# A change to a kernel

A Trainium2 kernel in raw Bass. Each change is traced through the code before it is run; then its result is given, and at the end why.

## The inputs

The reference program's inputs, by name, type and shape:

~~~text
x: float32 [8, 512, 512]
ctx_1024: float32 [8, 77, 512]
L0_ffn_w1: float32 [2048, 512]
L0_ffn_b1: float32 [2048]
L0_ffn_w2: float32 [512, 2048]
L0_ffn_b2: float32 [512]
~~~

## The kernel

This version passes the check below.

~~~python
import concourse.bass as bass
from concourse import mybir
from concourse.alu_op_type import AluOpType as ALU
from contextlib import ExitStack
ACT = mybir.ActivationFunctionType
AX = mybir.AxisListType.X
F32 = mybir.dt.float32
BF16 = mybir.dt.bfloat16
P = 128
B, S, D = 8, 512, 512
T = 77
FF = 2048
Q = S // P
K = D // P
NF = FF // P
NT = B * Q
BIG = 1.0e30
EPS_LN = 1.0e-5
EPS_Q = 1.0e-8
MAGIC = 12582912.0
TWO23 = 8388608.0
C = P // B
CW = S // C + 1
SK = T + C - 1
RW = CW + 1
LAST = S - 1 - (C - 1) * CW
PAD = C * CW
DIAG = 40.0
OUT = 128.0
def constants(np):
    p = np.arange(P)
    c = RW - np.arange(RW, dtype=np.float32)
    step = np.eye(P) + np.where((p[:, None] // C == p[None, :] // C) & (p[:, None] == p[None, :] + 1), 1 / OUT, 0)
    first = np.where(p % C == 0, 0, BIG)
    begin = np.where(p % C == C - 1, RW - 1 - LAST, 0)
    return {
        "identity": np.eye(P, dtype=np.float32),
        "walk_step": step.astype(np.float32),
        "codes": np.broadcast_to(np.concatenate([c, c + DIAG]), (P, 2 * RW)).astype(np.float32).copy(),
        "ends": np.stack([first, begin], 1).astype(np.float32),
    }
WB = 8
RECIP_BITS = float(0x7EF311C3)
I32 = mybir.dt.int32
def build(nc, x, ctx_in, w1, b1, w2, b2, identity, walk_step, codes_in, ends_in, out):
    with ExitStack() as stack:
        def sb(name, shape, dt=F32):
            return stack.enter_context(nc.sbuf_tensor(name, shape, dt))
        def sem(name):
            return stack.enter_context(nc.semaphore(name))
        big = sb("big", [P, 4 * NF * S])
        xq_store = sb("xq_store", [P, NF * S])
        w1q_store = sb("w1q_store", [P, 2 * Q * S])
        w2q_store = sb("w2q_store", [P, 2 * Q * S])
        ctx_rows = sb("ctx_rows", [P, B, D])
        ybuf = sb("ybuf", [P, 4, 512])
        ident = sb("ident", [P, P])
        identb = sb("identb", [P, P], BF16)
        walk = sb("walk", [P, P], BF16)
        codes = sb("codes", [P, 2 * RW])
        ends = sb("ends", [P, 2])
        stats = sb("stats", [P, 2, Q, 6])
        mv = sb("mv", [P, 2, Q, 2])
        small = sb("small", [P, 2, 7, Q])
        aa = sb("aa", [P, B])
        tiny = sb("tiny", [P, 1])
        magic = sb("magic", [P, 1])
        walked = sb("walked", [P, SK], BF16)
        wcodes = sb("wcodes", [P, 4, SK], BF16)
        span = sb("span", [P, 2, P])
        rmax = sb("rmax", [P, 2, Q])
        part = sb("part", [P, 8])
        ymax = sb("ymax", [P, NT + 4])
        wsc = sb("wsc", [P, 3, 20])
        bcol = sb("bcol", [P, NF + K])
        aff = sb("aff", [P, 6, NF])
        qrow = sb("qrow", [1, 8])
        qsc = sb("qsc", [P, 2, 2])
        onesr = sb("onesr", [1, P])
        hmax = sb("hmax", [P, B * 4 + 3])
        x2_dram = nc.dram_tensor("x2_dram", (B, P, Q, D), F32, kind="Internal").ap()
        h_dram = nc.dram_tensor("h_dram", (4, P, NF * S), F32, kind="Internal").ap()
        cost_dram = nc.dram_tensor("cost_dram", (B, C * (SK + 1) * CW), F32, kind="Internal").ap()
        s2_dram = nc.dram_tensor("s2_dram", (K, P), F32, kind="Internal").ap()
        b2_dram = nc.dram_tensor("b2_dram", (K, P), F32, kind="Internal").ap()
        half = 2 * NF * S
        X = big[:, 0:half].rearrange("p (b q d) -> p b q d", b=B, q=Q)
        Y2T = big[:, half:2 * half].rearrange("p (b k s) -> p b k s", b=B, k=K)
        H = big[:, :].rearrange("p (n f s) -> p n f s", n=4, f=NF)
        o = half
        R = big[:, o:o + (SK + 2) * RW]
        o += (SK + 2) * RW
        M = big[:, o:o + SK * RW]
        o += SK * RW
        COST = big[:, o:o + SK * CW]
        o += SK * CW
        L = big[:, o:o + SK * RW]
        o += SK * RW
        F = big[:, o:o + SK * RW]
        o += SK * RW
        assert o <= 2 * half
        ctxT = F[:, 0:K * B * T].rearrange("p (k n) -> p k n", k=K)
        dist = [z[:, 0:4 * PAD].rearrange("p (n s) -> p n s", n=4) for z in (R, M)]
        bbw = R[:, 4 * PAD:4 * PAD + 2 * Q * T].rearrange("p (n q i) -> p n q i", n=2, q=Q)
        tail = big[:, 2 * half - 2048:2 * half]
        spans = [tail[0:T, 264 * n:264 * n + 264].bitcast(BF16) for n in range(2)]
        path = [tail[0:T, 528 + 264 * n:792 + 264 * n].bitcast(BF16) for n in range(2)]
        HI, MID, LO = [xq_store[0:T, 2048 * n:2048 * n + 2048].bitcast(BF16).rearrange("p (b d) -> p b d", b=B)
                       for n in range(3)]
        RAW = xq_store[:, :].rearrange("p (n s) -> p n s", n=NF)
        XQ = xq_store[:, :].bitcast(BF16).rearrange("p (b k s) -> p b k s", b=B, k=K)
        HQ = xq_store[:, :].bitcast(BF16).rearrange("p (n f s) -> p n f s", n=2, f=NF)
        Y = w1q_store[:, :].rearrange("p (n q d) -> p n q d", n=2, q=Q)
        YT = w2q_store[:, :].rearrange("p (n k s) -> p n k s", n=2, k=K)
        W1 = w1q_store[:, :].bitcast(BF16).rearrange("p (k f) -> p k f", k=K)
        W2 = w2q_store[:, :].bitcast(BF16).rearrange("p (f d) -> p f d", f=NF)
        XB = w1q_store[:, :].rearrange("p (n q d) -> p n q d", n=2, q=Q)
        s2row = ctx_rows[:, 0, :]
        b2row = ctx_rows[:, 1, :]
        wqb = ybuf[:, :, :].rearrange("p n s -> p (n s)").bitcast(BF16).rearrange("p (n s) -> p n s", n=8)
        bank = [stack.enter_context(nc.psum_tensor(f"bank{n}", [P, 512], F32)) for n in range(8)]
        s_dve = sem("s_dve")
        s_way = sem("s_way")
        s_w2m = sem("s_w2m")
        s_small = sem("s_small")
        s_stat = sem("s_stat")
        s_aa = sem("s_aa")
        s_sq = sem("s_sq")
        s_e = sem("s_e")
        s_const = sem("s_const")
        s_ctx = sem("s_ctx")
        s_x = [sem(f"s_xin{b}") for b in range(B)]
        s_raw = [sem(f"s_raw{n}") for n in range(3)]
        s_zero = sem("s_zero")
        s_gz = sem("s_gz")
        s_gw = [sem(f"s_gw{n}") for n in range(2)]
        s_cost = sem("s_cost")
        s_tiny = sem("s_tiny")
        s_wmax = sem("s_wmax")
        s_ctp = sem("s_ctp")
        s_ctc = sem("s_ctc")
        s_var = sem("s_var")
        s_sd = sem("s_sd")
        s_y = sem("s_y")
        s_ytp = sem("s_ytp")
        s_ytc = sem("s_ytc")
        s_bb = sem("s_bb")
        s_d = sem("s_d")
        s_d2 = sem("s_d2")
        s_s0 = sem("s_s0")
        s_rc = sem("s_rc")
        s_c = sem("s_c")
        s_v = sem("s_v")
        s_wt = sem("s_wt")
        s_wq = sem("s_wq")
        s_wtp = sem("s_wtp")
        s_wtc = sem("s_wtc")
        s_dp = sem("s_dp")
        s_look = sem("s_look")
        s_step = sem("s_step")
        s_dsk = sem("s_dsk")
        s_dskp = sem("s_dskp")
        s_ab = sem("s_ab")
        s_path = sem("s_path")
        s_ex = sem("s_ex")
        s_hi = sem("s_hi")
        s_r1 = sem("s_r1")
        s_mid = sem("s_mid")
        s_lo = sem("s_lo")
        s_x2 = sem("s_x2")
        s_nb = sem("s_nb")
        s_y2 = sem("s_y2")
        s_y2p = sem("s_y2p")
        s_y2c = sem("s_y2c")
        s_spill = sem("s_spill")
        s_mx = sem("s_mx")
        s_mxp = sem("s_mxp")
        s_qr = sem("s_qr")
        s_qb = sem("s_qb")
        s_qs = sem("s_qs")
        s_xt = sem("s_xt")
        s_xg = sem("s_xg")
        s_xq = sem("s_xq")
        s_aff = sem("s_aff")
        s_l1 = sem("s_l1")
        s_h = sem("s_h")
        s_hm = sem("s_hm")
        s_hsp = [sem(f"s_hsp{n}") for n in range(4)]
        s_hre = [sem(f"s_hre{n}") for n in range(4)]
        s_ht = sem("s_ht")
        s_hq = sem("s_hq")
        s_xb = [sem(f"s_xb{n}") for n in range(2)]
        s_xbb = sem("s_xbb")
        s_l2 = sem("s_l2")
        s_o = sem("s_o")
        s_sum = sem("s_sum")
        s_out = [sem(f"s_out{n}") for n in range(2)]
        s_s2w = sem("s_s2w")
        s_s2r = sem("s_s2r")
        s_b1 = sem("s_b1")
        s_rows = sem("s_rows")
        s_b2w = sem("s_b2w")
        s_b2r = sem("s_b2r")
        block = stack.enter_context(nc.Block())
        x_v = x.rearrange("b (q p) d -> b p q d", p=P)
        out_v = out.rearrange("b (q p) d -> b p q d", p=P)
        w1_v = w1.rearrange("(n p) d -> p n d", p=P)
        w2_v = w2.rearrange("(n p) (h f) -> p n h f", p=P, h=4)
        order = [4, 5, 6, 7, 0, 1, 2, 3]
        @block.sync
        def _(sp):
            sp.dma_start(X[:, 0, :, :], x_v[0]).then_inc(s_x[0], 16)
            for dst, src in ((ident[:, :], identity), (ybuf[:, 0, 0:P], walk_step), (codes[:, :], codes_in),
                             (ends[:, :], ends_in)):
                sp.dma_start(dst, src).then_inc(s_const, 16)
            sp.dma_start(ctx_rows[0:T, :, :], ctx_in.rearrange("b i d -> i b d")).then_inc(s_ctx, 16)
            for b in range(1, 3):
                sp.dma_start(X[:, b, :, :], x_v[b]).then_inc(s_x[b], 16)
            for n in range(2):
                sp.dma_start(RAW[:, 8 * n:8 * n + 8, :], w1_v[:, 8 * n:8 * n + 8, :]).then_inc(s_raw[n], 16)
                sp.dma_start(X[:, 3 + n, :, :], x_v[3 + n]).then_inc(s_x[3 + n], 16)
            for b in range(5, B):
                sp.dma_start(X[:, b, :, :], x_v[b]).then_inc(s_x[b], 16)
            with nc.allow_non_contiguous_dma(reason="2048 words, off the critical path"):
                sp.dma_start(bcol[:, 0:NF], b1.rearrange("(n p) -> p n", p=P)).then_inc(s_b1, 16)
                sp.dma_start(bcol[:, NF:NF + K], b2.rearrange("(n p) -> p n", p=P)).then_inc(s_b1, 16)
            sp.wait_ge(s_zero, 1)
            for b in range(B):
                sp.dma_start(cost_dram[b, 0:C * SK * CW].rearrange("(c t) -> c t", c=C),
                             COST[C * b:C * b + C, :]).then_inc(s_gz, 16)
            sp.dma_start(cost_dram[:, C * SK * CW:].rearrange("b (o n) -> (b o) n", o=1),
                         COST[0:B, 0:C * CW]).then_inc(s_gz, 16)
            sp.wait_ge(s_gz, 16 * (B + 1))
            def read_costs(b):
                sp.wait_ge(s_gw[b % 2], 16 * (b // 2 + 1))
                sp.dma_start(COST[C * b:C * b + C, :],
                             cost_dram[b, 0:C * SK * CW].rearrange("(c t) -> c t", c=C)).then_inc(s_cost, 16)
            for b in range(B):
                sp.wait_ge(s_c, b + 1)
                skewed = cost_dram[b].rearrange("(c z) -> c z", c=C)[:, 0:T * CW]
                sp.dma_start(skewed.rearrange("c (i j) -> i c j", j=CW),
                             dist[b % 2][0:T, 3, :].rearrange("i (c j) -> i c j", j=CW)).then_inc(s_gw[b % 2], 16)
                if b >= 1:
                    read_costs(b - 1)
            read_costs(B - 1)
            sp.wait_ge(s_wq, NF)
            sp.dma_start(RAW.rearrange("p (n h) s -> p n h s", n=4), w2_v).then_inc(s_raw[2], 16)
            for b in range(B):
                sp.wait_ge(s_x2, (b + 1) * Q)
                sp.dma_start(x2_dram[b], X[:, b, :, :]).then_inc(s_spill, 16)
            sp.wait_ge(s_s2w, 16)
            sp.wait_ge(s_lo, B)
            sp.dma_start(s2row, s2_dram.rearrange("n (o p) -> o (n p)", o=1).broadcast_to([P, D])).then_inc(s_s2r, 16)
            for n in range(4):
                for g in range(4):
                    sp.wait_ge(s_h, n * NF + 4 * g + 4)
                    sp.dma_start(h_dram[n, :, g * 2048:g * 2048 + 2048],
                                 H[:, n, 4 * g:4 * g + 4, :]).then_inc(s_hsp[n], 16)
            for i in range(B):
                if i == 0:
                    sp.wait_ge(s_spill, 16 * B)
                    sp.wait_ge(s_l1, B * NF)
                if i >= 2:
                    sp.wait_ge(s_out[i % 2], 16 * (i // 2))
                sp.dma_start(XB[:, i % 2, :, :], x2_dram[order[i]]).then_inc(s_xb[i % 2], 16)
                if i == 0:
                    sp.wait_ge(s_rows, 1)
                    with nc.allow_non_contiguous_dma(reason="512 words"):
                        sp.dma_start(b2_dram.rearrange("n p -> p n"), aff[:, 1, 0:K]).then_inc(s_b2w, 16)
                    sp.wait_ge(s_b2w, 16)
                    sp.dma_start(b2row, b2_dram.rearrange("n (o p) -> o (n p)", o=1)
                                 .broadcast_to([P, D])).then_inc(s_b2r, 16)
                if i < 4:
                    for g in range(4):
                        sp.wait_ge(s_hq, 4 * i + g + 4)
                        if g == 0:
                            sp.wait_ge(s_hsp[i], 64)
                        sp.dma_start(H[:, i, 4 * g:4 * g + 4, :],
                                     h_dram[i, :, g * 2048:g * 2048 + 2048]).then_inc(s_hre[i], 16)
                if i >= 1:
                    sp.wait_ge(s_sum, Q * i)
                    sp.dma_start(out_v[order[i - 1]], XB[:, (i - 1) % 2, :, :]).then_inc(s_out[(i - 1) % 2], 16)
            for q in range(Q):
                sp.wait_ge(s_sum, Q * (B - 1) + q + 1)
                sp.dma_start(out_v[order[B - 1]][:, q, :], XB[:, (B - 1) % 2, q, :]).then_inc(s_out[(B - 1) % 2], 16)
            sp.wait_ge(s_out[0], 16 * B // 2)
            sp.wait_ge(s_out[1], 16 * (B // 2 - 1 + Q))
        @block.gpsimd
        def _(pool):
            g = nc.gpsimd
            g.memset(COST, 0.0).then_inc(s_zero, 1)
            g.memset(tiny[:, :], 1e-30).then_inc(s_tiny, 1)
            g.memset(onesr[:, :], 1.0).then_inc(s_tiny, 1)
            g.memset(magic[:, :], MAGIC).then_inc(s_tiny, 1)
            for n in range(2):
                g.memset(dist[n][0:T, 3, S:PAD], BIG).then_inc(s_tiny, 1)
            pool.wait_ge(s_const, 64)
            g.tensor_copy(identb[:, :], ident[:, :]).then_inc(s_tiny, 1)
            g.tensor_copy(walk[:, :], ybuf[:, 0, 0:P]).then_inc(s_tiny, 1)
            pool.wait_ge(s_tiny, 7)
            for b in range(B):
                t = dist[b % 2][0:T]
                pool.wait_ge(s_sq, b + 1)
                g.tensor_tensor(t[:, 2, 0:S], t[:, 0, 0:S], t[:, 2, 0:S], ALU.subtract).then_inc(s_v, 1)
                pool.wait_ge(s_v, b + 1)
                pool.wait_ge(s_rc, b + 1)
                g.tensor_tensor(t[:, 2, 0:S], t[:, 2, 0:S], t[:, 3, 0:S], ALU.mult).then_inc(s_e, 1)
            for n in range(2 * NF):
                pool.wait_ge(s_wt, n + 1)
                if n >= 8:
                    pool.wait_ge(s_wtp, n - 7)
                g.tensor_scalar(wqb[:, n % 8, :], RAW[:, n % NF, :], -MAGIC, 1.0, ALU.add,
                                ALU.mult).then_inc(s_wq, 1)
                if n == NF + 7:
                    for b in range(B):
                        pool.wait_ge(s_hi, b + 1)
                        g.tensor_tensor(ctx_rows[0:T, b, :], ctx_rows[0:T, b, :], HI[:, b, :],
                                        ALU.subtract).then_inc(s_r1, 1)
            for b in range(B):
                pool.wait_ge(s_mid, b + 1)
                g.tensor_tensor(LO[:, b, :], ctx_rows[0:T, b, :], MID[:, b, :], ALU.subtract).then_inc(s_lo, 1)
            for b in range(B):
                pool.wait_ge(s_ab, b + 1)
                if b >= 2:
                    pool.wait_ge(s_ex, Q * (b - 1))
                g.tensor_tensor(path[b % 2], spans[0], spans[1], ALU.mult).then_inc(s_path, 1)
            pool.wait_ge(s_qs, 1)
            for b in range(1, B, 2):
                pool.wait_ge(s_y2c, (b + 1) * K)
                for k in range(K):
                    ins = g.tensor_scalar(Y2T[:, b, k, :], Y2T[:, b, k, :], qsc[:, 0, 1:2], MAGIC, ALU.mult, ALU.add)
                ins.then_inc(s_xg, 1)
            pool.wait_ge(s_b2r, 16)
            for i in range(B):
                pool.wait_ge(s_xb[i % 2], 16 * (i // 2 + 1))
                for q in range(Q):
                    g.tensor_tensor(XB[:, i % 2, q, :], XB[:, i % 2, q, :], b2row, ALU.add).then_inc(s_xbb, 1)
                for q in range(Q):
                    n = i * Q + q
                    pool.wait_ge(s_xbb, n + 1)
                    pool.wait_ge(s_o, n + 1)
                    g.tensor_tensor(XB[:, i % 2, q, :], XB[:, i % 2, q, :], ybuf[:, q, :], ALU.add).then_inc(s_sum, 1)
        @block.scalar
        def _(act):
            a = nc.scalar
            ID = ACT.Identity
            for n in range(2 * K):
                act.wait_ge(s_ctp, n + 1)
                k, h = n // 2, n % 2
                a.activation(ctxT[:, k, 4 * T * h:4 * T * h + 4 * T], bank[n % 4][:, 0:4 * T], ID).then_inc(s_ctc, 1)
            def root(n, wait):
                act.wait_ge(s_var, wait)
                a.activation(small[:, n % 2, 1, :], small[:, n % 2, 0, :], ACT.Sqrt).then_inc(s_sd, 1)
            def costs(b):
                t = dist[b % 2][0:T]
                act.wait_ge(s_d, b + 1)
                if b >= 2:
                    act.wait_ge(s_c, b - 1)
                a.activation(t[:, 0, 0:S], bank[4 + b % 2][0:T, :], ACT.Relu, bias=aa[0:T, b:b + 1],
                             scale=-2.0).then_inc(s_d2, 1)
                act.wait_ge(s_d2, b + 1)
                a.activation(t[:, 1, 0:S], t[:, 0, 0:S], ACT.Sqrt, bias=tiny[0:T, :]).then_inc(s_s0, 1)
                act.wait_ge(s_s0, b + 1)
                a.activation(t[:, 2, 0:S], t[:, 1, 0:S], ACT.Square).then_inc(s_sq, 1)
            act.wait_ge(s_tiny, 7)
            root(0, 1)
            for b in range(B):
                if b >= 2:
                    act.wait_ge(s_aa, b - 1)
                a.activation(ybuf[0:T, 1 + b % 2, :], ctx_rows[0:T, b, :], ACT.Square,
                             accum_out=aa[0:T, b:b + 1]).then_inc(s_aa, 1)
            act.wait_ge(s_aa, B)
            root(1, 2)
            for b in range(B):
                if b >= 2:
                    act.wait_ge(s_d, b - 1)
                for k in range(K):
                    act.wait_ge(s_ytp, b * K + k + 1)
                    a.activation(YT[:, b % 2, k, :], bank[k][:, :], ID).then_inc(s_ytc, 1)
                if b >= 1:
                    costs(b - 1)
                if b + 2 < B:
                    root(b, b + 3)
            costs(B - 1)
            for n in range(2 * NF + 2):
                if n < 2 * NF:
                    if n == 0:
                        act.wait_ge(s_wmax, 1)
                    if n >= NF and n % 4 == 0:
                        act.wait_ge(s_wmax, 2 + (n - NF) // 4)
                    col = n if n < NF else NF + (n - NF) // 4
                    a.activation(RAW[:, n % NF, :], RAW[:, n % NF, :], ID, bias=magic[:, :],
                                 scale=wsc[:, 2, col:col + 1]).then_inc(s_wt, 1)
                m = n - 2
                if m >= 0:
                    act.wait_ge(s_wtp, m + 1)
                    src = bank[m % 2][:, 0:256].bitcast(BF16).rearrange("p (k f) -> p k f", k=4)
                    if m < NF:
                        dst = W1[:, :, m * P:m * P + P]
                    else:
                        dt_, h = (m - NF) // 4, (m - NF) % 4
                        dst = W2[:, 4 * h:4 * h + 4, dt_ * P:dt_ * P + P]
                    a.activation(dst, src, ID).then_inc(s_wtc, 1)
                if n == NF + 4:
                    act.wait_ge(s_wq, NF + 4)
                    for b in range(B):
                        a.activation(HI[:, b, :], ctx_rows[0:T, b, :], ID).then_inc(s_hi, 1)
                if n == NF + 8:
                    act.wait_ge(s_wq, NF + 8)
                    for b in range(B):
                        act.wait_ge(s_r1, b + 1)
                        a.activation(MID[:, b, :], ctx_rows[0:T, b, :], ID).then_inc(s_mid, 1)
            with nc.allow_non_contiguous_dma(reason="512 words, off the critical path"):
                act.dma_start(s2_dram.rearrange("n p -> p n"), wsc[:, 1, NF:NF + 4]).then_inc(s_s2w, 16)
            def tokens_up(b):
                a.activation(Y2T[:, b, :, :], Y2T[:, b, :, :], ID, bias=magic[:, :],
                             scale=qsc[:, 0, 1:2]).then_inc(s_xt, 1)
            root(0, B + 1)
            for b in range(B):
                act.wait_ge(s_nb, b + 1)
                if b >= 1:
                    act.wait_ge(s_y2p, K * b)
                for q in range(Q):
                    a.activation(ybuf[:, q, :], X[:, b, q, :], ID, bias=small[:, b % 2, 6, q:q + 1],
                                 scale=small[:, b % 2, 5, q:q + 1]).then_inc(s_y2, 1)
                if b + 1 < B:
                    root(b + 1, B + b + 2)
                else:
                    act.wait_ge(s_qs, 1)
                    tokens_up(0)
                for k in range(K):
                    act.wait_ge(s_y2p, b * K + k + 1)
                    a.activation(Y2T[:, b, k, :], bank[k][:, :], ID).then_inc(s_y2c, 1)
            act.wait_ge(s_y2c, B * K)
            tokens_up(2)
            act.wait_ge(s_aff, 1)
            act.wait_ge(s_spill, 16 * B)
            for n in range(B):
                if n == 2:
                    act.wait_ge(s_xq, B)
                for f in range(NF):
                    if n >= 4 and f == 0:
                        act.wait_ge(s_hsp[n - 4], 64)
                    act.wait_ge(s_l1, n * NF + f + 1)
                    if n >= 4 and f % 4 == 0:
                        act.wait_ge(s_hm, (n - 4) * 4 + f // 4 + 1)
                    a.activation(H[:, n % 4, f, :], bank[f % 8][:, :], ACT.Relu, bias=aff[:, 1, f:f + 1],
                                 scale=aff[:, 0, f:f + 1]).then_inc(s_h, 1)
                    if n * NF + f in (7, 15):
                        tokens_up(4 + 2 * (f // 8))
            act.wait_ge(s_qs, 2)
            for i in range(B):
                for g in range(4):
                    if i >= 4:
                        act.wait_ge(s_hre[i - 4], 64)
                    for f, m in [(f, 1) for f in range(4)] if i + g == 0 else [(4 * g, 4)]:
                        a.activation(H[:, i % 4, f:f + m, :], H[:, i % 4, f:f + m, :], ID,
                                     bias=magic[:, :], scale=qsc[:, 1, 1:2]).then_inc(s_ht, 1)
        @block.vector
        def _(dve):
            v = nc.vector
            chain = [0]
            def link(ins):
                chain[0] += 1
                ins.then_inc(s_dve, 1)
                dve.wait_ge(s_dve, chain[0])
            smalls = [0]
            def small_done(ins):
                smalls[0] += 1
                ins.then_inc(s_small, 1)
            def after_small():
                dve.wait_ge(s_small, smalls[0])
            def one_bn(b, q, src, base):
                v.bn_stats(stats[:, b % 2, q, :], src).then_inc(s_stat, 1)
            def rsqrt_step(b, n):
                m = small[:, b % 2]
                after_small()
                if n == 0:
                    small_done(v.reciprocal(m[:, 2, :], m[:, 1, :]))
                elif n == 1:
                    small_done(v.tensor_tensor(m[:, 3, :], m[:, 2, :], m[:, 2, :], ALU.mult))
                elif n == 2:
                    small_done(v.tensor_tensor(m[:, 3, :], m[:, 3, :], m[:, 0, :], ALU.mult))
                elif n == 3:
                    small_done(v.tensor_scalar(m[:, 3, :], m[:, 3, :], -0.5, 1.5, ALU.mult, ALU.add))
                else:
                    small_done(v.tensor_tensor(m[:, 5, :], m[:, 2, :], m[:, 3, :], ALU.mult))
            def variance(b, n):
                dve.wait_ge(s_stat, n)
                for q in range(Q):
                    v.bn_aggr(mv[:, b % 2, q, :], stats[:, b % 2, q, :]).then_inc(s_small, 1)
                smalls[0] += Q
                after_small()
                v.tensor_scalar(small[:, b % 2, 0, :], mv[:, b % 2, :, 1], EPS_LN, None, ALU.add).then_inc(s_var, 1)
            def w1_max(n):
                if n % 8 == 0:
                    dve.wait_ge(s_raw[n // 8], 16)
                v.tensor_reduce(wsc[:, 0, n:n + 1], RAW[:, n, :], AX, ALU.max,
                                apply_absolute_value=True).then_inc(s_dve, 1)
                chain[0] += 1
            for b in range(B + 4):
                p = b - 1
                if b < B:
                    dve.wait_ge(s_x[b], 16)
                for q in range(Q):
                    if b < B:
                        v.bn_stats(stats[:, b % 2, q, :], X[:, b, q, :]).then_inc(s_stat, 1)
                    if 0 <= p < B:
                        if q == 0:
                            dve.wait_ge(s_sd, p + 1)
                        rsqrt_step(p, q)
                if 0 <= p < B:
                    rsqrt_step(p, 4)
                    m = small[:, p % 2]
                    after_small()
                    small_done(v.tensor_tensor(m[:, 4, :], m[:, 5, :], m[:, 5, :], ALU.mult))
                if b < B:
                    variance(b, Q * (b + 1))
                if 0 <= p < B:
                    if p >= 2:
                        dve.wait_ge(s_ytp, K * (p - 1))
                    for q in range(Q):
                        v.tensor_scalar(Y[:, p % 2, q, :], X[:, p, q, :], mv[:, p % 2, q, 0:1], m[:, 5, q:q + 1],
                                        ALU.subtract, ALU.mult).then_inc(s_y, 1)
                    after_small()
                    small_done(v.tensor_tensor(m[:, 4, :], m[:, 4, :], mv[:, p % 2, :, 1], ALU.mult))
                if b - 3 >= 0 and b - 3 < B:
                    n = b - 3
                    t = dist[n % 2][0:T]
                    dve.wait_ge(s_s0, n + 1)
                    if n >= 2:
                        dve.wait_ge(s_gw[n % 2], 16 * (n // 2))
                    v.tensor_scalar(t[:, 3, 0:S].bitcast(I32), t[:, 1, 0:S].bitcast(I32), -1.0, RECIP_BITS, ALU.mult,
                                    ALU.add).then_inc(s_rc, 1)
                if 3 <= b < 11:
                    w1_max(2 * (b - 3))
                if 0 <= p < B:
                    after_small()
                    if p >= 2:
                        dve.wait_ge(s_d, p - 1)
                    v.tensor_scalar(bbw[:, p % 2, :, :], m[:, 4, :].unsqueeze(2).broadcast_to([P, Q, T]), -0.5 * D,
                                    None, ALU.mult).then_inc(s_bb, 1)
                if 3 <= b < 11:
                    w1_max(2 * (b - 3) + 1)
                if b - 3 >= 0 and b - 3 < B:
                    dve.wait_ge(s_e, n + 1)
                    v.scalar_tensor_tensor(out=t[:, 3, 0:S], in0=t[:, 1, 0:S], scalar=2.0, in1=t[:, 2, 0:S],
                                           op0=ALU.mult, op1=ALU.add).then_inc(s_c, 1)
            dve.wait_ge(s_dve, chain[0])
            link(v.tensor_scalar(wsc[:, 1, 0:NF], wsc[:, 0, 0:NF], EPS_Q, 1.0 / 127.0, ALU.max, ALU.mult))
            v.reciprocal(wsc[:, 2, 0:NF], wsc[:, 1, 0:NF]).then_inc(s_wmax, 1)
            def row(t, a, n):
                return R[:, t * RW + a:t * RW + a + n]
            left = [C * (i // C) + (i % C - 1) % C for i in range(32)]
            for n in range(2):
                dve.wait_ge(s_gw[n], 16 * B // 2)
            link(v.memset(R[:, 0:2 * RW], BIG))
            link(v.tensor_copy(R[:, 0:1], ends[:, 0:1]))
            R3 = R.rearrange("p (t j) -> p t j", j=RW)
            L3 = L.rearrange("p (t j) -> p t j", j=RW)
            F3 = F.rearrange("p (t j) -> p t j", j=RW)
            v.memset(L3[:, :, 0:1], 0.0).then_inc(s_dve, 1)
            v.memset(F3[:, :, 0:1], OUT).then_inc(s_dve, 1)
            chain[0] += 2
            v.tensor_tensor(M[:, 0:CW], row(0, 1, CW), row(0, 0, CW), ALU.min).then_inc(s_dp, 1)
            dve.wait_ge(s_cost, 16 * B)
            for t in range(SK):
                dve.wait_ge(s_dp, 1 + 3 * t)
                v.tensor_tensor_scan(row(t + 1, 1, CW), M[:, t * CW:t * CW + CW], COST[:, t * CW:t * CW + CW],
                                     row(t + 1, 0, 1), ALU.min, ALU.add).then_inc(s_dp, 1)
                v.tensor_tensor(F3[:, t, 1:RW], row(t, 0, CW), row(t, 1, CW), ALU.is_le).then_inc(s_dve, 1)
                dve.wait_ge(s_dp, 2 + 3 * t)
                if t + 1 < SK:
                    v.tensor_tensor(M[:, (t + 1) * CW:(t + 2) * CW], row(t + 1, 1, CW), row(t + 1, 0, CW),
                                    ALU.min).then_inc(s_dp, 1)
                    v.stream_shuffle(row(t + 2, 0, 1), row(t + 1, CW, 1), left).then_inc(s_dp, 1)
                v.tensor_tensor(L3[:, t, 1:RW], row(t + 1, 0, CW), M[:, t * CW:t * CW + CW],
                                ALU.is_lt).then_inc(s_dve, 1)
            chain[0] += 2 * SK
            dve.wait_ge(s_dve, chain[0])
            N3 = M.rearrange("p (t j) -> p t j", j=RW)
            def way_on(k, n):
                e = SK - k * WB
                a = max(e - WB, 0)
                if e <= 0:
                    return
                if n == 0:
                    v.scalar_tensor_tensor(out=F3[:, a:e, 1:RW], in0=F3[:, a:e, 1:RW], scalar=DIAG + 1,
                                           in1=codes[:, 1:RW].unsqueeze(1).broadcast_to([P, e - a, CW]),
                                           op0=ALU.mult, op1=ALU.add).then_inc(s_way, 1)
                elif n == 1:
                    dve.wait_ge(s_way, 3 * k + 1)
                    v.scalar_tensor_tensor(out=F3[:, a:e, 1:RW], in0=L3[:, a:e, 1:RW], scalar=0.0,
                                           in1=F3[:, a:e, 1:RW], op0=ALU.is_equal, op1=ALU.mult).then_inc(s_way, 1)
                else:
                    dve.wait_ge(s_way, 3 * k + 2)
                    v.tensor_tensor_scan(M[:, a * RW:e * RW], L[:, a * RW:e * RW], F[:, a * RW:e * RW], OUT,
                                         ALU.mult, ALU.add).then_inc(s_way, 1)
            def w2_max(j):
                n, i = j // 11, j % 11
                if n >= K:
                    return
                col = wsc[:, :, NF + n:NF + n + 1]
                if j == 0:
                    dve.wait_ge(s_raw[2], 16)
                if i < 8:
                    if i == 0 and n:
                        dve.wait_ge(s_w2m, 10 * n)
                    v.tensor_reduce(part[:, i:i + 1], RAW[:, 4 * n + i // 2, 256 * (i % 2):256 * (i % 2) + 256], AX,
                                    ALU.max, apply_absolute_value=True).then_inc(s_w2m, 1)
                elif i == 8:
                    dve.wait_ge(s_w2m, 10 * n + 8)
                    v.tensor_reduce(col[:, 0, :], part[:, :], AX, ALU.max).then_inc(s_w2m, 1)
                elif i == 9:
                    dve.wait_ge(s_w2m, 10 * n + 9)
                    v.tensor_scalar(col[:, 1, :], col[:, 0, :], EPS_Q, 1.0 / 127.0, ALU.max,
                                    ALU.mult).then_inc(s_w2m, 1)
                else:
                    dve.wait_ge(s_w2m, 10 * n + 10)
                    v.reciprocal(col[:, 2, :], col[:, 1, :]).then_inc(s_wmax, 1)
            for n in range(3):
                way_on(0, n)
            both = codes[:, :].rearrange("p (n j) -> p n j", n=2)
            junk = COST[:, 0:2 * RW].rearrange("p (n j) -> p n j", n=2)
            for n in range(SK):
                t = SK - 1 - n
                if n:
                    dve.wait_ge(s_step, n)
                if n % WB == 0:
                    dve.wait_ge(s_way, 3 * (n // WB) + 3)
                at = ends[:, 1:2] if n == 0 else bank[6][:, t:t + 1]
                v.scalar_tensor_tensor(out=junk, in0=both, scalar=at,
                                       in1=N3[:, t, :].unsqueeze(1).broadcast_to([P, 2, RW]), op0=ALU.is_equal,
                                       op1=ALU.mult, accum_out=walked[:, t:t + 1]).then_inc(s_look, 1)
                if n % WB < 3:
                    way_on(n // WB + 1, n % WB)
                else:
                    w2_max((WB - 3) * (n // WB) + n % WB - 3)
            dve.wait_ge(s_look, SK)
            link(v.tensor_copy(wcodes[:, 0, SK - 1:SK], ends[:, 1:2]))
            link(v.tensor_copy(wcodes[:, 0, 0:SK - 1], bank[6][:, 0:SK - 1]))
            link(v.tensor_scalar(wcodes[:, 1, :], wcodes[:, 0, :], DIAG + 0.5, -DIAG, ALU.is_ge, ALU.mult))
            link(v.tensor_tensor(wcodes[:, 2, :], wcodes[:, 0, :], wcodes[:, 1, :], ALU.add))
            link(v.tensor_scalar(wcodes[:, 1, :], walked[:, :], DIAG + 0.5, -DIAG - 1, ALU.is_ge, ALU.mult))
            v.tensor_tensor(wcodes[:, 3, :], walked[:, :], wcodes[:, 1, :], ALU.add).then_inc(s_dsk, 1)
            dve.wait_ge(s_dskp, 1)
            link(v.tensor_copy(span[0:T, :, :], bank[7][0:T, 0:2 * P].rearrange("p (n c) -> p n c", n=2)))
            def on_path(b):
                c3 = codes[0:T, 1:RW].unsqueeze(1).broadcast_to([T, C, CW])
                sp3 = span[0:T, :, :].rearrange("p n (c b) -> p n b c", b=B)
                if b >= 1:
                    dve.wait_ge(s_path, b)
                for n, op in ((0, ALU.is_ge), (1, ALU.is_le)):
                    ins = v.tensor_tensor(spans[n].rearrange("p (c j) -> p c j", c=C), c3,
                                          sp3[:, n, b, :].unsqueeze(2).broadcast_to([T, C, CW]), op)
                ins.then_inc(s_ab, 1)
            on_path(0)
            on_path(1)
            for b in range(B + 1):
                p = b - 1
                m = small[:, p % 2]
                if b >= 2:
                    dve.wait_ge(s_y2, Q * (b - 1))
                for q in range(Q):
                    n = b * Q + q
                    if b < B:
                        dve.wait_ge(s_ex, n + 1)
                        v.tensor_tensor_reduce(X[:, b, q, :], bank[4 + n % 4][:, :], X[:, b, q, :], 1.0, -3.0e38,
                                               ALU.add, ALU.max, rmax[:, b % 2, q:q + 1]).then_inc(s_x2, 1)
                    if p >= 0:
                        if q == 0:
                            dve.wait_ge(s_sd, B + p + 1)
                        rsqrt_step(p, q)
                for q in range(Q):
                    if b < B:
                        dve.wait_ge(s_x2, b * Q + q + 1)
                        v.bn_stats(stats[:, b % 2, q, :], X[:, b, q, :]).then_inc(s_stat, 1)
                    if p >= 0 and q == 0:
                        rsqrt_step(p, 4)
                    elif p >= 0 and q == 1:
                        after_small()
                        v.scalar_tensor_tensor(out=m[:, 6, :], in0=mv[:, p % 2, :, 0], scalar=-1.0, in1=m[:, 5, :],
                                               op0=ALU.mult, op1=ALU.mult).then_inc(s_nb, 1)
                        small_done(v.tensor_tensor(m[:, 4, :], rmax[:, p % 2, :], mv[:, p % 2, :, 0], ALU.subtract))
                    elif p >= 0 and q == 2:
                        after_small()
                        small_done(v.tensor_tensor(ymax[:, p * Q:p * Q + Q], m[:, 4, :], m[:, 5, :], ALU.mult))
                if b < B:
                    variance(b, Q * (B + b + 1))
                if b + 2 < B:
                    on_path(b + 2)
            after_small()
            def step_size(n, src):
                v.tensor_reduce(ymax[:, NT + n:NT + n + 1], src, AX, ALU.max).then_inc(s_mx, 1)
                dve.wait_ge(s_mxp, n + 1)
                link(v.tensor_reduce(qrow[:, 0:1], bank[7][0:1, 0:P], AX, ALU.max))
                link(v.tensor_scalar(qrow[:, 1:2], qrow[:, 0:1], EPS_Q, 1.0 / 255.0, ALU.max, ALU.mult))
                v.reciprocal(qrow[:, 2:3], qrow[:, 1:2]).then_inc(s_qr, 1)
                dve.wait_ge(s_qb, n + 1)
                v.tensor_copy(qsc[:, n, :], bank[6][:, 0:2]).then_inc(s_qs, 1)
                dve.wait_ge(s_qs, n + 1)
            def on_grid(dst, bias, scale, t, done):
                link(v.reciprocal(t[0], scale))
                link(v.tensor_tensor(t[0], bias, t[0], ALU.mult))
                link(v.scalar_tensor_tensor(out=t[1], in0=t[0], scalar=-1.0, in1=t[0], op0=ALU.mult, op1=ALU.max))
                link(v.tensor_scalar(t[2], t[1], TWO23, TWO23, ALU.add, ALU.subtract))
                link(v.tensor_tensor(t[3], t[1], t[2], ALU.subtract))
                link(v.scalar_tensor_tensor(out=t[3], in0=t[1], scalar=TWO23, in1=t[3], op0=ALU.is_ge, op1=ALU.mult))
                link(v.tensor_tensor(t[2], t[2], t[3], ALU.add))
                link(v.tensor_scalar(t[0], t[0], 0.0, 2.0, ALU.is_ge, ALU.mult))
                link(v.scalar_tensor_tensor(out=t[2], in0=t[0], scalar=-1.0, in1=t[2], op0=ALU.add, op1=ALU.mult))
                v.tensor_tensor(dst, t[2], scale, ALU.mult).then_inc(done, 1)
            step_size(0, ymax[:, 0:NT])
            def tokens_down(b):
                dve.wait_ge(s_xg if b % 2 else s_xt, b // 2 + 1)
                v.tensor_scalar(XQ[:, b, :, :], Y2T[:, b, :, :], MAGIC, 0.0, ALU.subtract, ALU.max).then_inc(s_xq, 1)
            dve.wait_ge(s_wtp, 2 * NF)
            tokens_down(0)
            link(v.tensor_scalar(aff[:, 0, :], wsc[:, 1, 0:NF], qsc[:, 0, 0:1], None, ALU.mult))
            dve.wait_ge(s_b1, 32)
            on_grid(aff[:, 1, :], bcol[:, 0:NF], aff[:, 0, :], [aff[:, 2 + i, :] for i in range(4)], s_aff)
            for b in range(1, B):
                tokens_down(b)
            for n in range(B * 4 - 1):
                dve.wait_ge(s_h, 4 * n + 4)
                tb, g = n // 4, n % 4
                v.tensor_reduce(hmax[:, n:n + 1], H[:, tb % 4, 4 * g:4 * g + 4, :].rearrange("p f s -> p (f s)"), AX,
                                ALU.max).then_inc(s_hm, 1)
            for f in range(NF - 4, NF):
                dve.wait_ge(s_h, (B - 1) * NF + f + 1)
                n = B * 4 - 1 + f - (NF - 4)
                v.tensor_reduce(hmax[:, n:n + 1], H[:, (B - 1) % 4, f, :], AX, ALU.max).then_inc(s_hm, 1)
            dve.wait_ge(s_hm, B * 4 + 3)
            step_size(1, hmax[:, :])
            link(v.tensor_scalar(aff[:, 0, 0:K], wsc[:, 1, NF:NF + K], qsc[:, 1, 0:1], None, ALU.mult))
            on_grid(aff[:, 1, 0:K], bcol[:, NF:NF + K], aff[:, 0, 0:K], [aff[:, 2 + i, 0:K] for i in range(4)], s_rows)
            dve.wait_ge(s_s2r, 16)
            def hidden(i):
                for g in range(4):
                    if i >= 2 and g == 0:
                        dve.wait_ge(s_l2, Q * (i - 1))
                    for f, m in [(f, 1) for f in range(4)] if i + g == 0 else [(4 * g, 4)]:
                        dve.wait_ge(s_ht, f + 1 if m == 1 else 4 * i + g + 4)
                        v.tensor_scalar(HQ[:, i % 2, f:f + m, :], H[:, i % 4, f:f + m, :], MAGIC, 255.0,
                                        ALU.subtract, ALU.min).then_inc(s_hq, 1)
            hidden(0)
            link(v.tensor_scalar(s2row, s2row, qsc[:, 1, 0:1], None, ALU.mult))
            for i in range(B):
                if i + 1 < B:
                    hidden(i + 1)
                for q in range(Q):
                    n = i * Q + q
                    dve.wait_ge(s_l2, n + 1)
                    if n >= 4:
                        dve.wait_ge(s_sum, n - 3)
                    v.tensor_tensor(ybuf[:, q, :], bank[n % 4][:, :], s2row, ALU.mult).then_inc(s_o, 1)
        @block.tensor
        def _(pe):
            t = nc.tensor
            pe.wait_ge(s_ctx, 16)
            pe.wait_ge(s_const, 64)
            for n in range(2 * K):
                k, h = n // 2, n % 2
                if n >= 4:
                    pe.wait_ge(s_ctc, n - 3)
                for j in range(4):
                    last = t.transpose(bank[n % 4][:, T * j:T * j + T],
                                       ctx_rows[0:T, 4 * h + j, k * P:k * P + P], ident[0:T, 0:T])
                last.then_inc(s_ctp, 1)
            def turn(b):
                for k in range(K):
                    if b == 0 and k == 0:
                        pe.wait_ge(s_ctc, 2 * K)
                    if b >= 1:
                        pe.wait_ge(s_ytc, (b - 1) * K + k + 1)
                    for q in range(Q):
                        if k == 0:
                            pe.wait_ge(s_y, b * Q + q + 1)
                        last = t.transpose(bank[k][:, q * P:q * P + P], Y[:, b % 2, q, k * P:k * P + P], ident[:, :])
                    last.then_inc(s_ytp, 1)
            def distances(b):
                d = bank[4 + b % 2][0:T, :]
                pe.wait_ge(s_ytc, (b + 1) * K)
                if b >= 2:
                    pe.wait_ge(s_d2, b - 1)
                pe.wait_ge(s_bb, b + 1)
                for k in range(K):
                    t.matmul(d, ctxT[:, k, b * T:b * T + T], YT[:, b % 2, k, :], start=(k == 0), stop=False)
                for q in range(Q):
                    last = t.matmul(d[:, q * P:q * P + P], bbw[:, b % 2, q, :], ident[:, :], start=False,
                                    stop=(q == Q - 1))
                last.then_inc(s_d, 1)
            for b in range(B):
                turn(b)
                if b >= 1:
                    distances(b - 1)
            distances(B - 1)
            def turn_weights(n, k):
                if k == 0:
                    pe.wait_ge(s_wq, n + 1)
                    if n == 0:
                        pe.wait_ge(s_ytc, B * K)
                    if n >= 2:
                        pe.wait_ge(s_wtc, n - 1)
                ins = t.transpose(bank[n % 2][:, 64 * k:64 * k + 64].bitcast(BF16), wqb[:, n % 8, k * P:k * P + P],
                                  identb[:, :])
                if k == 3:
                    ins.then_inc(s_wtp, 1)
            for n in range(NF):
                for k in range(4):
                    turn_weights(n, k)
            for n in range(SK - 1):
                c = SK - 1 - n
                pe.wait_ge(s_look, n + 1)
                t.matmul(bank[6][:, c - 1:c], walk[:, :], walked[:, c:c + 1], start=True, stop=True).then_inc(s_step, 1)
                if n >= 31:
                    turn_weights(NF + (n - 31) // 4, (n - 31) % 4)
            for j in range(SK - 1 - 31, 4 * NF):
                turn_weights(NF + j // 4, j % 4)
            pe.wait_ge(s_dsk, 1)
            for n in range(2):
                for c in range(C):
                    last = t.matmul(bank[7][0:T, n * P + c * B:n * P + c * B + B], wcodes[:, 2 + n, c:c + T],
                                    identb[:, c:c + C * (B - 1) + 1:C], start=True, stop=True)
            last.then_inc(s_dskp, 1)
            def gather(b):
                pe.wait_ge(s_path, b + 1)
                pe.wait_ge(s_lo, b + 1)
                for q in range(Q):
                    n = b * Q + q
                    if n == 0:
                        pe.wait_ge(s_d2, B)
                    if n >= 4:
                        pe.wait_ge(s_x2, n - 3)
                    for part_, first in ((HI, True), (MID, False), (LO, False)):
                        last = t.matmul(bank[4 + n % 4][:, :], path[b % 2][:, q * P:q * P + P], part_[:, b, :],
                                        start=first, stop=(part_ is LO))
                    last.then_inc(s_ex, 1)
            def turn2(b):
                for k in range(K):
                    if b == 0 and k == 0:
                        pe.wait_ge(s_wtc, 2 * NF)
                    if b >= 1:
                        pe.wait_ge(s_y2c, (b - 1) * K + k + 1)
                    for q in range(Q):
                        if k == 0:
                            pe.wait_ge(s_y2, b * Q + q + 1)
                        last = t.transpose(bank[k][:, q * P:q * P + P], ybuf[:, q, k * P:k * P + P], ident[:, :])
                    last.then_inc(s_y2p, 1)
            def spread(n):
                pe.wait_ge(s_mx, n + 1)
                t.transpose(bank[7][0:1, 0:P], ymax[:, NT + n:NT + n + 1], ident[:, :]).then_inc(s_mxp, 1)
                pe.wait_ge(s_qr, n + 1)
                t.matmul(bank[6][:, 0:2], onesr[:, :], qrow[:, 1:3], start=True, stop=True).then_inc(s_qb, 1)
            gather(0)
            for b in range(B):
                if b + 1 < B:
                    gather(b + 1)
                else:
                    pe.wait_ge(s_x2, B * Q)
                    spread(0)
                turn2(b)
            pe.wait_ge(s_qs, 1)
            pe.wait_ge(s_y2c, B * K)
            for b in range(B):
                pe.wait_ge(s_xq, b + 1)
                for f in range(NF):
                    n = b * NF + f
                    if n >= 8:
                        pe.wait_ge(s_h, n - 7)
                    for k in range(K):
                        last = t.matmul(bank[f % 8][:, :], W1[:, k, f * P:f * P + P], XQ[:, b, k, :],
                                        start=(k == 0), stop=(k == K - 1))
                    last.then_inc(s_l1, 1)
            pe.wait_ge(s_h, B * NF)
            spread(1)
            for g in range(4):
                for q in range(Q):
                    for f in range(4 * g, 4 * g + 4):
                        if q == 0:
                            pe.wait_ge(s_hq, f + 1 if g == 0 else g + 4)
                        last = t.matmul(bank[q][:, :], HQ[:, 0, f, q * P:q * P + P], W2[:, f, :],
                                        start=(f == 0), stop=(f == NF - 1))
                    if g == 3:
                        last.then_inc(s_l2, 1)
            for i in range(1, B):
                for q in range(Q):
                    n = i * Q + q
                    pe.wait_ge(s_o, n - 3)
                    for f in range(NF):
                        if q == 0 and f % 4 == 0:
                            pe.wait_ge(s_hq, 4 * i + f // 4 + 4)
                        last = t.matmul(bank[n % 4][:, :], HQ[:, i % 2, f, q * P:q * P + P], W2[:, f, :],
                                        start=(f == 0), stop=(f == NF - 1))
                    last.then_inc(s_l2, 1)
_INS = ["x", "ctx_1024", "L0_ffn_w1", "L0_ffn_b1", "L0_ffn_w2", "L0_ffn_b2"]
def kernel(**inputs):
    import numpy as np
    import concourse.bacc as bacc
    from concourse.bass_utils import run_bass_kernel_spmd as run
    nc = bacc.Bacc("TRN2", target_bir_lowering=False, num_devices=1, dynamic_dma_scratch_size=1024)
    arrays, args = {}, []
    for name in _INS:
        arrays[f"in_{name}"] = np.ascontiguousarray(inputs[name])
    for name, a in constants(np).items():
        arrays[f"const_{name}"] = a
    for name, a in arrays.items():
        args.append(nc.dram_tensor(name, a.shape, mybir.dt.from_np(a.dtype), kind="ExternalInput").ap())
    out = nc.dram_tensor("out_0", (B, S, D), F32, kind="ExternalOutput").ap()
    build(nc, *args, out)
    r = run(nc, [arrays], core_ids=[0])
    return r.results[0]["out_0"]
~~~

## The check

Each version is built for the chip and then run in the instruction-level simulator with its race detector on. The run must end, and the outputs must be finite and agree with the reference within bounds. A version can fail by a data race, a semaphore race, a deadlock, NaN or inf, wrong values, a read of memory that it has not written, or a refusal by the build. The simulator fills memory that was never written with NaN and refuses most reads of bytes that still belong to an earlier tile.

## Change 1, to the kernel above

~~~diff
--- before.py
+++ after.py
@@ -311,14 +311,16 @@
                     pool.wait_ge(s_wtp, n - 7)
                 g.tensor_scalar(wqb[:, n % 8, :], RAW[:, n % NF, :], -MAGIC, 1.0, ALU.add,
                                 ALU.mult).then_inc(s_wq, 1)
-                if n == NF + 7:
-                    for b in range(B):
+                if n in (NF + 3, NF + 7):
+                    for b in range(n - NF - 3, n - NF + 1):
                         pool.wait_ge(s_hi, b + 1)
                         g.tensor_tensor(ctx_rows[0:T, b, :], ctx_rows[0:T, b, :], HI[:, b, :],
                                         ALU.subtract).then_inc(s_r1, 1)
-            for b in range(B):
-                pool.wait_ge(s_mid, b + 1)
-                g.tensor_tensor(LO[:, b, :], ctx_rows[0:T, b, :], MID[:, b, :], ALU.subtract).then_inc(s_lo, 1)
+                if n in (NF + 11, NF + 15):
+                    pool.wait_ge(s_wq, NF + 12)
+                    for b in range(n - NF - 11, n - NF - 7):
+                        pool.wait_ge(s_mid, b + 1)
+                        g.tensor_tensor(LO[:, b, :], ctx_rows[0:T, b, :], MID[:, b, :], ALU.subtract).then_inc(s_lo, 1)
             for b in range(B):
                 pool.wait_ge(s_ab, b + 1)
                 if b >= 2:
@@ -382,30 +384,39 @@
                 if b + 2 < B:
                     root(b, b + 3)
             costs(B - 1)
-            for n in range(2 * NF + 2):
-                if n < 2 * NF:
-                    if n == 0:
-                        act.wait_ge(s_wmax, 1)
-                    if n >= NF and n % 4 == 0:
-                        act.wait_ge(s_wmax, 2 + (n - NF) // 4)
-                    col = n if n < NF else NF + (n - NF) // 4
-                    a.activation(RAW[:, n % NF, :], RAW[:, n % NF, :], ID, bias=magic[:, :],
-                                 scale=wsc[:, 2, col:col + 1]).then_inc(s_wt, 1)
-                m = n - 2
-                if m >= 0:
-                    act.wait_ge(s_wtp, m + 1)
-                    src = bank[m % 2][:, 0:256].bitcast(BF16).rearrange("p (k f) -> p k f", k=4)
-                    if m < NF:
-                        dst = W1[:, :, m * P:m * P + P]
-                    else:
-                        dt_, h = (m - NF) // 4, (m - NF) % 4
-                        dst = W2[:, 4 * h:4 * h + 4, dt_ * P:dt_ * P + P]
-                    a.activation(dst, src, ID).then_inc(s_wtc, 1)
-                if n == NF + 4:
+            def weights(n):
+                if n >= NF and n % 4 == 0:
+                    act.wait_ge(s_wmax, 2 + (n - NF) // 4)
+                col = n if n < NF else NF + (n - NF) // 4
+                a.activation(RAW[:, n % NF, :], RAW[:, n % NF, :], ID, bias=magic[:, :],
+                             scale=wsc[:, 2, col:col + 1]).then_inc(s_wt, 1)
+            def turned(m):
+                act.wait_ge(s_wtp, m + 1)
+                src = bank[m % 4][:, 0:256].bitcast(BF16).rearrange("p (k f) -> p k f", k=4)
+                if m < NF:
+                    dst = W1[:, :, m * P:m * P + P]
+                else:
+                    dt_, h = (m - NF) // 4, (m - NF) % 4
+                    dst = W2[:, 4 * h:4 * h + 4, dt_ * P:dt_ * P + P]
+                a.activation(dst, src, ID).then_inc(s_wtc, 1)
+            act.wait_ge(s_wmax, 1)
+            for n in range(NF + 2):
+                if n < NF:
+                    weights(n)
+                if n >= 2:
+                    turned(n - 2)
+            for t in range(5):
+                if t < 4:
+                    for n in range(NF + 4 * t, NF + 4 * t + 4):
+                        weights(n)
+                if t == 0:
                     act.wait_ge(s_wq, NF + 4)
                     for b in range(B):
                         a.activation(HI[:, b, :], ctx_rows[0:T, b, :], ID).then_inc(s_hi, 1)
-                if n == NF + 8:
+                else:
+                    for n in range(NF + 4 * t - 4, NF + 4 * t):
+                        turned(n)
+                if t == 1:
                     act.wait_ge(s_wq, NF + 8)
                     for b in range(B):
                         act.wait_ge(s_r1, b + 1)
@@ -800,9 +811,9 @@
                     pe.wait_ge(s_wq, n + 1)
                     if n == 0:
                         pe.wait_ge(s_ytc, B * K)
-                    if n >= 2:
-                        pe.wait_ge(s_wtc, n - 1)
-                ins = t.transpose(bank[n % 2][:, 64 * k:64 * k + 64].bitcast(BF16), wqb[:, n % 8, k * P:k * P + P],
+                    if n >= 4:
+                        pe.wait_ge(s_wtc, n - 3)
+                ins = t.transpose(bank[n % 4][:, 64 * k:64 * k + 64].bitcast(BF16), wqb[:, n % 8, k * P:k * P + P],
                                   identb[:, :])
                 if k == 3:
                     ins.then_inc(s_wtp, 1)
@@ -853,10 +864,11 @@
                 pe.wait_ge(s_qr, n + 1)
                 t.matmul(bank[6][:, 0:2], onesr[:, :], qrow[:, 1:3], start=True, stop=True).then_inc(s_qb, 1)
             gather(0)
-            for b in range(B):
-                if b + 1 < B:
-                    gather(b + 1)
-                else:
+            gather(1)
+            for b in range(B):
+                if b + 2 < B:
+                    gather(b + 2)
+                elif b == B - 1:
                     pe.wait_ge(s_x2, B * Q)
                     spread(0)
                 turn2(b)
~~~

### Trace

1. Hunks in order.
   - Pool: the residual `ctx_rows -= HI` splits into batches 0..3 at n = NF+3 and 4..7 at n = NF+7. The LO loop moves inside at n = NF+11 and NF+15, with `pool.wait_ge(s_wq, NF + 12)` added. It touches s_hi, s_r1, s_mid, s_lo, ctx_rows and xq_store.
   - Scalar: the weight loop becomes `weights` and `turned`. W1 keeps a lag of two, and W2 goes in groups of four with a lag of one group. It touches s_wt, s_wtc, s_wtp, HI and MID.
   - Tensor: `turn_weights` uses `bank[n % 4]` and waits `s_wtc, n - 3`.
   - Tensor: `gather` runs two batches ahead of `turn2`, on banks 4..7.

2. Pool and HI. NF = 16. At n = 19 Pool issues its 20th s_wq increment, then waits s_hi 1..4. ACT at t = 0 has issued weights 16..19, then waits `s_wq, NF + 4` = 20 and writes HI. Can each be waiting for the other? The 20th increment precedes Pool's wait, and ACT's wait needs nothing later. At n = 23 Pool waits s_hi 5..8, which the same ACT loop gives. s_r1 still counts batches in order, 1..4 then 5..8.

3. Overlay bytes. RAW rows are 512 words and HI, MID and LO are 2048 words each, so HI lies on RAW rows 0..3, MID on 4..7 and LO on 8..11. HI after s_wq 20 follows Pool's reads of rows 0..3 (n = 16..19). MID after s_wq 24 follows rows 4..7. LO is now written at n = 27, while rows 12..15 are still pending. Is any reader of rows 8..11 left? Pool's own reads are n = 24..27, and the Trainium skill warns that consecutive Pool instructions are no barrier between its cores. The added wait for s_wq 28 covers exactly those. DVE's maxima of rows 8..11 precede s_wmax 4, which ACT waited for before weights(24); Pool then waited s_wt 28. Covered.

4. LO's inputs. LO[b] reads `ctx_rows[b]`, last written by Pool itself under s_r1, and MID[b]. ACT waits `s_r1, b + 1` before MID[b], and Pool waits `s_mid, b + 1`, so both inputs have landed. The s2row DMA over ctx_rows still waits `s_lo, B`. Batches are 0..3 at n = 27 and 4..7 at n = 31, and s_lo totals 8.

5. ACT counts. First loop: weights 0..15 and turned 0..15, ending with s_wtc 16. Then t = 1 turns 16..19, t = 2 turns 20..23, t = 3 turns 24..27, and t = 4 turns 28..31; s_wtc ends at 32, in order. weights covers 16..31 in four groups, and `n % 4 == 0` asks s_wmax 2, 3, 4 and 5. The loop variable `t` is harmless, since `costs` binds its own local.

6. PSUM banks. Transposes n = 0..3 now use banks 0..3. Were 2 and 3 busy? Their last use was `turn`, which ACT read into YT; n = 0 waits `s_ytc, B * K`. distances use banks 4 and 5, the walk bank 6 and the spans bank 7. Trip n = 4 waits s_wtc 1, meaning turned(0) has read bank 0; n = 20 waits s_wtc 17 (turned(16)); n = 31 waits s_wtc 28 (turned(27), bank 3). PE writes and ACT reads therefore meet on a bank only in order. turn2 waits `s_wtc, 2 * NF`.

7. Deadlock through the walk. PE issues turn_weights(16 + m) at walk step n = 31 + 4m and holds later steps while it waits; DVE makes s_wmax inside the same walk. Does any group need a maximum that lies after the blocked step?
   - w2_max j = 10, 21, 32 and 43 gives s_wmax 2..5. With j = 5(n//8) + n%8 - 3, these fall at DVE n = 19, 36, 53 and 70.
   - turn_weights(20), step 47, needs s_wtc 17. ACT t = 1 first issues weights(20), needing s_wmax 3 at DVE 36. That is before 47.
   - t = 1 needs s_wtp 17..20 for its turns; turn_weights(19) ends at step 46.
   - turn_weights(24), step 63, needs s_wtc 21, from t = 2 after s_wmax 4 at DVE 53; turned(23) needs s_wtp 24, which comes at step 62.
   - turn_weights(28), step 79, needs s_wtc 25, after s_wmax 5 at DVE 70. turn_weights(27), at 75, needs only s_wtc 24, from t = 2.
   - With SK = 92 the walk ends at n = 90, which is turn 30 with k = 3; the trailing loop does turn 31, needing s_wtc 28.

   No cycle appears.

8. Pool within the same chain. Pool n waits s_wtp n - 7: n = 27 needs 20 and n = 31 needs 24. At n = 20 it needs s_wt 21, issued after HI, and HI needs only s_wq 20. MID at t = 1 needs s_r1 8, from Pool n = 23, which needs s_wt 24 (issued earlier in t = 1) and s_wtp 16. LO at n = 27 waits s_mid 4, issued in t = 1, before weights(24). Pool n = 28 needs s_wt 29 from t = 3. That needs turned(20..23), hence s_wtp 24 and s_wq 24, all earlier. The order is acyclic.

9. gather order. gather(0) fills banks 4..7 (n = 0..3); gather(1) waits s_x2 1..4, one per bank. gather(2), before turn2(0), waits s_x2 5..8, which DVE iteration 1 makes. Does that iteration need turn2(0)? It waits for s_ex 5..8 (gather(1)) and s_sd B+1 (ACT's first root), and its s_y2 wait starts only at b = 2. So no.
   A middle case: gather(5) before turn2(3) waits s_x2 up to 20, from DVE iteration 4. That waits s_y2 12, batch 2 on ACT, which needs `s_y2p, K * 2`, that is turn2(1). turn2(2) is already issued ahead of gather(5).
   Last: gather(7) before turn2(5) needs iteration 6, s_y2 20, batch 4, and turn2(3). Satisfied.

10. path buffers. path[b % 2] for batch b+2 is written after s_ex Q*(b+1), so gather(b) is finished. gather(b+2) waits s_path b+3, which needs s_ab b+3 from `on_path(b + 2)` at the end of DVE iteration b. That iteration waits only for batch b-2's s_y2. The tail holding path lies on Y2T batch 7, and ACT writes it in iteration 7 after s_nb 8, hence after gather(7) was consumed.

11. End of the tensor loop. At b = 6 neither branch runs; at b = 7 the `elif` waits `s_x2, B * Q` and runs spread(0) once, before turn2(7). Banks 6 and 7 are drained by then. Each batch is gathered once: 0, 1, then 2..7.

12. Forecast. The riskiest new access is the early LO write over RAW rows 8..11; `pool.wait_ge(s_wq, NF + 12)` closes it. Next are the grouped W2 turns against the walk, where each s_wmax comes ahead of the step that blocks. No value changes, since every product keeps its operands. The forecast is a pass.

Verdict before the run: it passes the check (chance of passing: 93 in 100).

### Result

The version passed the check.

## Why change 1 passed

A near version failed with a data race:

~~~text
RaceCondition: Single-core race (core 0)
WRITE(xq_store) without proper synchronization with prior op READ(xq_store) which is Pool instruction #62, but this WRITE is only synchronized with Pool instructions through #61.
Prior Instruction I-379 :  PL TensorScalarPtr wait:S[s_wtp]>=17 out=[dt.bfloat16@ybuf_set:[[4096, 128], [1, 512]]] in=[dt.float32@xq_store_set+4096:[[8192, 128], [1, 512]], -12582912, 1] op0=AluOpType.add reverse0=False op1=AluOpType.mult reverse1=False apply_transpose=False is_tensor_scalar_addr=False is_scalar_tensor_tensor=False is_tensor_tensor_scan=False negate_second_output=False  update:S[s_wq]++1
[cut]
~~~

From that version to this one:

~~~diff
--- before.py
+++ after.py
@@ -318,4 +318,5 @@
                                         ALU.subtract).then_inc(s_r1, 1)
                 if n in (NF + 11, NF + 15):
+                    pool.wait_ge(s_wq, NF + 12)
                     for b in range(n - NF - 11, n - NF - 7):
                         pool.wait_ge(s_mid, b + 1)
~~~

The weakest place is LO on RAW rows 8..11. LO starts 2 × 2048 = 4096 words into `xq_store`, which is row 8. The early write at n = NF + 11 = 27 follows Pool's reads of those rows at n = 24..27.

Without the added line, Pool's earlier waits reach too little. `s_wt` 28 comes in t = 2, after `turned` of 16..19 (`s_wtp` 20) and after MID, which needs `s_wq` 24 and `s_r1` 8. Nothing there covers the 25th `s_wq` increment.

The message fits. Its prior read has offset 4096 and `wait:S[s_wtp]>=17`, and n - 7 = 17 gives n = 24. Ordering "only … through #61" likely ends at the last `s_r1` subtraction. The write is likely the first LO, since the text is cut. `pool.wait_ge(s_wq, NF + 12)` demands 28 increments, so all four reads are done.

The old kernel was protected indirectly: LO stood after n = 31, whose `s_wt` 32 followed `turned(28)`, hence `s_wq` 29.

The deciding rule comes from the message: the checker wants the Pool write synchronized with Pool's earlier reads of the same bytes, by a wait or an explicit drain. The Trainium skill's warning about GPSIMD concerns partitions of different cores; both operands here start at partition 0, so it does not show harm on a chip.

The trace in hindsight. The forecast was right. Step 3 decided it: it found that n = 24..27 are the remaining readers and that the wait for 28 covers them, which the near version's message bears out. Step 10 has one false phrase: iteration b "waits only for batch b-2's s_y2". It also waits `s_ex, n + 1` for its own batch, `s_sd, B + p + 1` and, inside `on_path`, `s_path, b`; none of these needs a later gather, so the conclusion stands. The recounts of steps 5 to 9 hold, among them DVE trips 19, 36, 53 and 70 for `s_wmax` 2..5 and SK = 92. The pass settles the deadlock doubts of steps 7 to 9 and the bank reuse of step 6 in the simulator.

To carry over. When a Pool write into an overlaid buffer is moved earlier among reads of the same bytes, recount how far the existing waits reach in Pool's own increments, and check that one covers the last of those reads.
